# A change to a kernel

A Trainium2 kernel in raw Bass. Each change is traced through the code before it is run; then its result is given, and at the end why.

## The inputs

From the reference program:

~~~python
kernel_name = 'mk_decoder_preln_d1_seqx_r4_39f440'
~~~

The reference program's inputs, by name, type and shape:

~~~text
x: float32 [16, 128, 256]
ctx_1024: float32 [16, 128, 256]
L0_attn_W_qkv: float32 [256, 768]
L0_attn_W_proj: float32 [256, 256]
L0_attn_b_proj: float32 [256]
L0_attn_lambda_q1: float32 [8]
L0_attn_lambda_k1: float32 [8]
L0_attn_lambda_q2: float32 [8]
L0_attn_lambda_k2: float32 [8]
L0_attn_subln_w: float32 [16]
L0_xattn_Wq: float32 [256, 256]
L0_xattn_bq: float32 [256]
L0_xattn_Wk: float32 [256, 256]
L0_xattn_bk: float32 [256]
L0_xattn_Wv: float32 [256, 256]
L0_xattn_bv: float32 [256]
L0_xattn_Wf: float32 [256, 256]
L0_xattn_bf: float32 [256]
L0_ffn_router_w: float32 [256, 16]
L0_ffn_expert_bias: float32 [16]
L0_ffn_shared_w1: float32 [1, 256, 1024]
L0_ffn_shared_w2: float32 [1, 256, 1024]
L0_ffn_shared_w3: float32 [1, 1024, 256]
L0_ffn_routed_w1: float32 [16, 256, 256]
L0_ffn_routed_w2: float32 [16, 256, 256]
L0_ffn_routed_w3: float32 [16, 256, 256]
~~~

## The kernel

This version passes the check below. Parts that the changes do not touch are left out, as marked.

~~~python
from contextlib import ExitStack
import numpy as np
import concourse.bass as bass
from concourse import mybir
ALU = mybir.AluOpType
ACT = mybir.ActivationFunctionType
F32 = mybir.dt.float32
BF16 = mybir.dt.bfloat16
I32 = mybir.dt.int32
U32 = mybir.dt.uint32
AX_X = mybir.AxisListType.X
ds = bass.ds
P = 128
NB, D = 16, 256
T = NB * P
KT = D // P
H, HD = 16, 8
VD = 2 * HD
VP = 32
LAMBDA_INIT = 0.8 - 0.6 * float(np.exp(-0.3 * 12))
EPS = 1e-5
FLT_MAX = float(np.finfo(np.float32).max)
SQ_MAX = (FLT_MAX / VD) ** 0.5 * (1 - 2.0 ** -20)
SUM_MAX = FLT_MAX / VD ** 2
TEMPERATURE = 8.0
NE, RH, SH = 16, 256, 1024
NT = 2 * T // P + NE
ZT, EL = 4, 4
CB = 4
NC = NB // CB
CT = CB * P
PAIRS = [(0, 0), (1, 1), (0, 2), (0, 1), (1, 0), (2, 0)]
Q_RUNS = [(0, 0, 2), (2, 0, 1), (3, 0, 3)]
K_RUNS = [(0, 0, 3), (3, 1, 1), (4, 0, 1), (5, 0, 1)]
FETCHES = len(Q_RUNS) + len(K_RUNS) + 1
HU = H // 2
MU = 2 * HU
UNITS, LEAD = 4, 3
STEPS = 2 * NB
KQ = len(PAIRS) * HD
KM = KQ + 3
FS = SH // P
class Own:
    def __init__(self, eng, sem):
        self.eng, self.sem, self.n = eng, sem, 0
    def mark(self, ins):
        ins.then_inc(self.sem, 1)
        self.n += 1
    def settle(self):
        self.eng.wait_ge(self.sem, self.n)
def decoder_layer(nc, x, ctx_1024, W_qkv, W_proj, b_proj, lq1, lk1, lq2, lk2, subln_w,
# ... lines 52 to 54 left out
    with es:
        def sb(name, shape, dt=F32, stack=es):
            return stack.enter_context(nc.sbuf_tensor(name, shape, dt))
        def sem(name):
            return es.enter_context(nc.semaphore(name))
        ps = es.enter_context(nc.psum_tensor("ps", [P, 8, 512], F32))
        X = sb("X", [P, NB, D])
        ident = sb("ident", [P, P])
# ... lines 63 to 65 left out
        minus_half = sb("minus_half", [P, 64])
        bq_c = sb("bq_c", [P, KT])
        bk_c = sb("bk_c", [P, KT])
        sub_c = sb("sub_c", [P, 1])
        lam = sb("lam", [P, 4, HD])
        lw = sb("lw", [P, 8])
        neg_lam = sb("neg_lam", [P, 1])
# ... lines 73 to 86 left out
        norm = Norm("", sb, 0)
        xT = norm.xT
        p2 = ExitStack()
        Wp = sb("Wp", [P, 2, D], F32, p2)
        WT = {n: sb("WT" + n, [P, KT, D], F32, p2) for n in ("q", "k", "v", "f")}
        Cx = sb("Cx", [P, NB, D], F32, p2)
        bp_b = sb("bp_b", [P, D], F32, p2)
        bv_b = sb("bv_b", [P, D], F32, p2)
        bf_b = sb("bf_b", [P, D], F32, p2)
        zero = sb("zero", [P, D], F32, p2)
        fits = sb("fits", [P, CB * 16], F32, p2)
# ... lines 98 to 104 left out
        Wraw = sb("Wraw", [P, 4, KT, D], F32, p1)
        s2 = ExitStack()
        Qp, Kp = ([sb(f"pack_{n}{u}", [P, MU, 2 * P], BF16, s2) for u in range(UNITS)] for n in "qk")
# ... lines 108 to 113 left out
        OT = sb("OT", [P, 2, 512], F32, s2)
# ... lines 115 to 124 left out
        def wt(name, shape):
            return wts.enter_context(nc.sbuf_tensor(name, shape, F32, side="right"))
# ... lines 127 to 129 left out
        XN = wt("XN", [P, NB, D])
# ... lines 131 to 134 left out
        s3 = ExitStack()
        On = sb("On", [P, CB * 16, VD], F32, s3)
        oT = sb("oT", [P, CB, 2, P], F32, s3)
        xc = sb("xc", [P, CB, D], F32, s3)
        cT = sb("cT", [P, KT, CT], F32, s3)
        qT = sb("qT", [P, KT, CT], F32, s3)
        kT = sb("kT", [P, KT, CT], F32, s3)
        vp = sb("vp", [P, CB, D], F32, s3)
        nm = sb("nm", [P, CB], F32, s3)
        den = sb("den", [P, CB], F32, s3)
        pr_ = sb("pr_", [P, CB, P], F32, s3)
        pT = sb("pT", [P, CB, P], F32, s3)
        coT = sb("coT", [P, CB, KT * P], F32, s3)
        fo = xc
        s3.close()
        p2.close()
# ... lines 151 to 165 left out
        both = sb("both", [P, NB, NE], F32, sr)
        before = sb("before", [P, NB + 1, NE], F32, sr)
        back = sb("back", [P, NE], F32, sr)
        ones = sb("ones", [P, P], F32, sr)
        earlier = sb("earlier", [P, P], F32, sr)
# ... lines 171 to 188 left out
        V = Own(nc.vector, sem("vector_order"))
        G = Own(nc.gpsimd, sem("gpsimd_order"))
        x_in = [sem(f"x_in{c}") for c in range(NC)]
        W_in, later_in, ctx_in = sem("W_qkv_in"), sem("later_in"), sem("ctx_in")
# ... lines 193 to 201 left out
        m_put = [sem(f"max_put{q}") for q in range(4)]
        s_done, exped, valued, pv_done, o_turned, inverted, weighed, combined = (
            sem(n) for n in ("s_done", "exped", "valued", "pv_done", "o_turned", "inverted", "weighed", "combined"))
        wt_turned, wt_put, lam_summed, lam_exped, lam_made, wp_made = (
            sem(n) for n in ("wt_turned", "wt_put", "lam_summed", "lam_exped", "lam_made", "wp_made"))
        o_clipped, o_squared, o_summed, o_eps, o_scaled, bp_added, o_normed = (
            sem(n) for n in ("o_clipped", "o_squared", "o_summed", "o_eps", "o_scaled", "bp_added", "o_normed"))
        ctx_copied, ctx_turned, cT_put, keys_made, kT_put, vals_made, vp_put, o_made = (
            sem(n) for n in ("ctx_copied", "ctx_turned", "cT_put", "keys_made", "kT_put", "vals_made", "vp_put", "o_made"))
        x_added, ctx_added, q_made, qT_put, s_made, nm_made, p_exped, p_normed, p_turned, pT_put = (
            sem(n) for n in ("x_added", "ctx_added", "q_made", "qT_put", "s_made", "nm_made", "p_exped", "p_normed",
                             "p_turned", "pT_put"))
        co_made, coT_put, f_made, fo_put, gelued, x_done = (
            sem(n) for n in ("co_made", "coT_put", "f_made", "fo_put", "gelued", "x_done"))
        zeroed, xT_stored, XN_put = sem("x_slots_zeroed"), sem("xT_stored"), sem("XN_put")
        logits_made, logits_put, sigmoided = sem("logits_made"), sem("logits_put"), sem("sigmoided")
        xT_in = [sem(f"xT_in{c}") for c in range(NC)]
# ... lines 219 to 231 left out
        LATER_WEIGHTS, LATER = 16 * (n_later - UNITS), 16 * n_later
        CLEARED_V, CLEARED_G = 6, 5
        def rows(t, c):
            return t[:, c * CB:(c + 1) * CB, :]
        def attn_of(c):
            return Ob[:, c * CB:(c + 1) * CB, :, :, :, :].rearrange("p b a k i d -> p (b a k i) d")
        def wide2(v):
            return v[:, :].unsqueeze(1).to_broadcast([P, 2, D])
        def wide(v):
            return v[:, :].unsqueeze(1).to_broadcast([P, NB, NE])
        def per_token(v):
            return v.unsqueeze(2).to_broadcast([P, NB, NE])
        def flat(v):
            return v[:, :, :].rearrange("p j e -> p (j e)")
        def tensor_program():
            t = nc.tensor
            def turn(N, n):
                for j in range(CB):
                    t.wait_ge(N.normed, CB * n + j + 1)
                    if n and j == 0:
                        t.wait_ge(N.put, 2 * n)
                    for k in range(KT):
                        lo = (j % 2 * KT + k) * P
                        r = t.transpose(ps[:, N.bank + j // 2, lo:lo + P], N.xn[:, j, k * P:(k + 1) * P], ident[:, :])
                    if j % 2:
                        r.then_inc(N.turned, 1)
            def qkv(c):
                t.wait_ge(norm.put, 2 * (c + 1))
                for f in range(4):
                    if c:
                        t.wait_ge(rests, 4 * (c - 1) + f + 1)
                    for k in range(KT):
                        r = t.matmul(ps[:, 2 + f, :], Wqk[:, k, f, :, :].rearrange("p d m -> p (d m)"), xT[:, k, :],
                                     start=(k == 0), stop=(k == KT - 1))
                    r.then_inc(qk_made, 1)
                for j in range(CB):
                    if c or j >= 2:
                        t.wait_ge(vt_put, CB * c + j - 1)
                    for k in range(KT):
                        r = t.matmul(ps[:, 6 + j % 2, 0:D], xT[:, k, j * P:(j + 1) * P], Wqkv[:, k, 2 * D:3 * D],
                                     start=(k == 0), stop=(k == KT - 1))
                    r.then_inc(v_made, 1)
            def scores(s, g):
                u, lo, n = s // 2 % UNITS, (s % 2) * P, 4 * s + g
                if g == 0:
                    t.wait_ge(packed[u], 16 * FETCHES * (s // 2 // UNITS + 1))
                if n >= 2:
                    t.wait_ge(maxed, n - 1)
                for m in range(4):
                    r = t.matmul(ps[:, g % 2, m * P:(m + 1) * P], Qp[u][0:KM, 4 * g + m, lo:lo + P],
                                 Kp[u][0:KM, 4 * g + m, lo:lo + P], start=True, stop=True)
                r.then_inc(scored, 1)
            def turn_max(s):
                t.wait_ge(parted, s + 1)
                if s:
                    t.wait_ge(m_copied, s)
                t.transpose(ps[:, 7, 0:P // 2].bitcast(BF16), mpart[:, s % 4, :], identb[:, :]).then_inc(m_turned, 1)
            def exps(s, g):
# ... lines 290 to 294 left out
                for hh in range(2):
                    for m in range(2):
                        k = m * HU + 2 * g + hh
                        r = t.matmul(ps[:, 2 + g % 2, (2 * hh + m) * P:(2 * hh + m + 1) * P],
                                     Kp[u][0:KM, k, lo:lo + P], Qp[u][0:KM, k, lo:lo + P], start=True, stop=True)
                r.then_inc(s_done, 1)
            def pv(s, a):
                t.wait_ge(exped, 4 * s + 2 * a + 2)
                t.wait_ge(valued, s + 1)
                if s >= 2:
                    t.wait_ge(o_turned, s - 1)
                for h in range(4):
                    r = t.matmul(ps[VP * h:VP * (h + 1), 5 + s % 2, a * 2 * P:(a + 1) * 2 * P],
                                 Vs[:, s % 4, 4 * a + h, :],
                                 prob[:, (s % 2) * 4 + 2 * a + h // 2, h % 2 * 2 * P:(h % 2 + 1) * 2 * P],
                                 start=True, stop=True, tile_position=(0, VP * h))
                r.then_inc(pv_done, 1)
            def turn_weights():
                t.wait_ge(later_in, LATER)
                for i in range(4):
                    if i == 3:
                        t.wait_ge(wt_put, 3)
                    for e in range(KT):
                        for k in range(KT):
                            r = t.transpose(ps[:, 4 + i % 3, k * D + e * P:k * D + (e + 1) * P],
                                            Wraw[:, i, e, k * P:(k + 1) * P], ident[:, :])
                    r.then_inc(wt_turned, 1)
                t.wait_ge(wt_put, 4)
            def turn_context(c):
                t.wait_ge(ctx_copied, c + 1)
                for j in range(CB):
                    for k in range(KT):
                        lo = (j % 2 * KT + k) * P
                        r = t.transpose(ps[:, 6 + j // 2, lo:lo + P], xc[:, j, k * P:(k + 1) * P], ident[:, :])
                    if j % 2:
                        r.then_inc(ctx_turned, 1)
            def project_keys(c):
                t.wait_ge(cT_put, 2 * (c + 1))
                for e in range(KT):
                    for k in range(KT):
                        r = t.matmul(ps[:, 2 + e, :], WT["k"][:, k, e * P:(e + 1) * P], cT[:, k, :],
                                     start=(k == 0), stop=(k == KT - 1))
                    r.then_inc(keys_made, 1)
            def project_queries(c):
                t.wait_ge(norm.put, 2 * (NC + c + 1))
                if c:
                    t.wait_ge(fo_put, 2 * c)
                for e in range(KT):
                    for k in range(KT):
                        r = t.matmul(ps[:, 4 + e, :], WT["q"][:, k, e * P:(e + 1) * P], xT[:, k, :],
                                     start=(k == 0), stop=(k == KT - 1))
                    r.then_inc(q_made, 1)
            def project_values(c):
                t.wait_ge(kT_put, 2 * (c + 1))
                for j in range(CB):
                    for k in range(KT):
                        r = t.matmul(ps[:, 2 + j // 2, j % 2 * D:(j % 2 + 1) * D], cT[:, k, j * P:(j + 1) * P],
                                     WT["v"][:, k, :], start=(k == 0), stop=(k == KT - 1))
                    if j % 2:
                        r.then_inc(vals_made, 1)
            def project_o(c):
                t.wait_ge(vp_put, 2 * (c + 1))
                t.wait_ge(o_normed, c + 1)
                for j in range(CB):
                    for a in range(2):
                        r = t.matmul(ps[:, 2 + j // 2, j % 2 * D:(j % 2 + 1) * D], oT[:, j, a, :], Wp[:, a, :],
                                     start=(a == 0), stop=(a == 1))
                    if j % 2:
                        r.then_inc(o_made, 1)
            def route_logits(c, bank):
                t.wait_ge(norm3.put, 2 * (c + 1))
                for j in range(CB):
                    for k in range(KT):
                        r = t.matmul(ps[:, bank, j * NE:(j + 1) * NE], norm3.xT[:, k, j * P:(j + 1) * P], Wr[:, k, :],
                                     start=(k == 0), stop=(k == KT - 1))
                r.then_inc(logits_made, 1)
            def cross(c):
                more, route = c < NC - 1, c > 0
                if more:
                    turn_context(c + 1)
                    t.wait_ge(x_added, 2 * (c + 1))
                    project_keys(c + 1)
                if c:
                    t.wait_ge(p_exped, c)
                turn(norm, NC + c)
                project_queries(c)
                if route:
                    turn(norm3, c - 1)
                t.wait_ge(qT_put, 2 * (c + 1))
                t.wait_ge(kT_put, 2 * (c + 1))
                for j in range(CB):
                    for k in range(KT):
                        r = t.matmul(ps[:, 0, j * P:(j + 1) * P], qT[:, k, j * P:(j + 1) * P],
                                     kT[:, k, j * P:(j + 1) * P], start=(k == 0), stop=(k == KT - 1))
                r.then_inc(s_made, 1)
                if route:
                    route_logits(c - 1, 1)
                if more:
                    project_values(c + 1)
                for j in range(CB):
                    t.wait_ge(p_normed, CB * c + j + 1)
                    r = t.transpose(ps[:, 4, j * P:(j + 1) * P], pr_[:, j, :], ident[:, :])
                r.then_inc(p_turned, 1)
                t.wait_ge(pT_put, c + 1)
                t.wait_ge(vp_put, 2 * (c + 1))
                for j in range(CB):
                    for e in range(KT):
                        lo = (j % 2 * KT + e) * P
                        r = t.matmul(ps[:, 6 + j // 2, lo:lo + P], vp[:, j, e * P:(e + 1) * P], pT[:, j, :],
                                     start=True, stop=True)
                    if j % 2:
                        r.then_inc(co_made, 1)
                t.wait_ge(coT_put, 2 * (c + 1))
                for j in range(CB):
                    for k in range(KT):
                        r = t.matmul(ps[:, 4 + j // 2, j % 2 * D:(j % 2 + 1) * D], coT[:, j, k * P:(k + 1) * P],
                                     WT["f"][:, k, :], start=(k == 0), stop=(k == KT - 1))
                    if j % 2:
                        r.then_inc(f_made, 1)
                if more:
                    project_o(c + 1)
            def shared_up(c, f):
                n = FS * c + f
                if f == 0:
                    t.wait_ge(xT_in[c], 16)
                if n >= 2:
                    t.wait_ge(gated, n - 1)
                for w, bank in ((W1s, 2 * (f % 2)), (W2s, 2 * (f % 2) + 1)):
                    for k in range(KT):
                        r = t.matmul(ps[:, bank, :], w[:, k, f * P:(f + 1) * P], xTs[c % 2][:, k, :],
                                     start=(k == 0), stop=(k == KT - 1))
                r.then_inc(up_made, 1)
# ... lines 427 to 486 left out
            for j in range(LEAD):
                for g in range(4):
                    scores(j, g)
                if j == 0:
                    turn_weights()
                if j >= 1:
                    t.wait_ge(identb_made, 1)
                    turn_max(j - 1)
# ... lines 495 to 514 left out
            for c in range(NC):
                cross(c)
            t.wait_ge(shared_in, 48)
            t.wait_ge(fo_put, 2 * NC)
            t.wait_ge(p_exped, NC)
            shared_up(0, 0)
            shared_up(0, 1)
            t.wait_ge(coT_put, 2 * NC)
            turn(norm3, NC - 1)
            shared_up(0, 2)
            route_logits(NC - 1, 5)
# ... lines 526 to 560 left out
        def vector_program():
# ... lines 562 to 593 left out
            def split(c):
                if c < NC - 1:
                    v.wait_ge(x_in[c + 1], 16)
                    stats(norm, c + 1, c + 1)
                for f in range(4):
                    n = 4 * c + f
                    v.wait_ge(firsts, n + 1)
                    if n >= 2:
                        v.wait_ge(thirds, n - 1)
                    v.tensor_tensor(rest[:, f % 2, :], ps[:, 2 + f, :], part[:, 0, f, :], ALU.subtract).then_inc(rests, 1)
                    v.wait_ge(rests, n + 1)
                    if c and f == 0:
                        v.wait_ge(parts_stored, 96 * c)
                    v.tensor_copy(part[:, 1, f, :], rest[:, f % 2, :]).then_inc(seconds, 1)
                    if c < NC - 1 and f == 1:
                        normalize(norm, c + 1, c + 1)
            def max_of(s, g):
                n = 4 * s + g
                if g == 0 and s >= 4:
                    v.wait_ge(parted, s - 3)
                v.wait_ge(scored, n + 1)
                v.tensor_reduce(nmax[:, s % 4, 4 * g:4 * g + 4], ps[:, g % 2, :].rearrange("p (m t) -> p m t", m=4),
                                AX_X, ALU.max, negate=True).then_inc(maxed, 1)
# ... lines 617 to 625 left out
            def prepare_weights():
                v.wait_ge(later_in, LATER)
                for i in range(2):
                    r = v.tensor_tensor(lam[:, 2 * i, :], lam[:, 2 * i, :], lam[:, 2 * i + 1, :], ALU.mult)
                V.mark(r)
                V.settle()
                for i in range(2):
                    r = v.tensor_reduce(lw[:, i:i + 1], lam[:, 2 * i, :], AX_X, ALU.add)
                r.then_inc(lam_summed, 1)
                v.wait_ge(lam_exped, 1)
                V.mark(v.tensor_tensor(lw[:, 4:5], lw[:, 3:4], lw[:, 2:3], ALU.subtract))
                V.settle()
                v.tensor_scalar(neg_lam[:, :], lw[:, 4:5], -LAMBDA_INIT, None, ALU.add).then_inc(lam_made, 1)
                v.tensor_scalar(Wp[:, :, :], Wp[:, :, :], sub_c[:, 0:1], 1.0 - LAMBDA_INIT,
                                ALU.mult, ALU.mult).then_inc(wp_made, 1)
            def clip_o(c):
                v.wait_ge(combined, 2 * CB * (c + 1))
                V.mark(v.tensor_scalar(sq[:, :, :], attn_of(c), 1.0 / VD, SQ_MAX, ALU.mult, ALU.min))
                V.settle()
                v.tensor_scalar(sq[:, :, :], sq[:, :, :], -SQ_MAX, None, ALU.max).then_inc(o_clipped, 1)
# ... lines 646 to 656 left out
            def norm_o(c):
                if c:
                    v.wait_ge(o_scaled, c)
                V.mark(v.tensor_tensor(yo_[:, :], yo_[:, :], fits[:, :], ALU.mult))
                V.settle()
                V.mark(v.tensor_tensor(On[:, :, :], attn_of(c), yo_[:, :].unsqueeze(2).to_broadcast([P, 64, VD]), ALU.mult))
                V.settle()
                v.transpose(oT[:, :, :, :].rearrange("p b a t -> p (b a t)"),
                            On[:, :, :].rearrange("p b d -> p (b d)")).then_inc(o_normed, 1)
            def put_values(c):
                for i in range(2):
                    v.wait_ge(vals_made, 2 * c + i + 1)
                    v.tensor_tensor(vp[:, 2 * i:2 * i + 2, :], ps[:, 2 + i, :].rearrange("p (j d) -> p j d", j=2),
                                    wide2(bv_b), ALU.add).then_inc(vp_put, 1)
            def cross(c):
                more, route = c < NC - 1, c > 0
                for i in range(2):
                    v.wait_ge(o_made, 2 * c + i + 1)
                    v.wait_ge(bp_added, c + 1)
                    xi = X[:, c * CB + 2 * i:c * CB + 2 * i + 2, :]
                    v.tensor_tensor(xi, ps[:, 2 + i, :].rearrange("p (j d) -> p j d", j=2), xi, ALU.add).then_inc(x_added, 1)
                v.wait_ge(x_added, 2 * (c + 1))
                stats(norm, NC + c, c)
                normalize(norm, NC + c, c)
                if route:
                    v.wait_ge(x_done, 2 * c)
                    stats(norm3, c - 1, c - 1)
                if more:
                    clip_o(c + 1)
                if route:
                    if c >= 2:
                        v.wait_ge(XN_put, 16 * (c - 1))
                    normalize(norm3, c - 1, c - 1)
                if more:
                    sum_o(c + 1)
                v.wait_ge(s_made, c + 1)
                V.mark(v.tensor_reduce(nm[:, :], ps[:, 0, :].rearrange("p (j t) -> p j t", j=CB), AX_X, ALU.max, negate=True))
                V.settle()
                v.tensor_scalar(nm[:, :], nm[:, :], 1.0 / TEMPERATURE, None, ALU.mult).then_inc(nm_made, 1)
                if route:
                    v.wait_ge(logits_made, c)
                    v.tensor_copy(score[:, (c - 1) * CB:c * CB, :].rearrange("p j e -> p (j e)"),
                                  ps[:, 1, 0:CB * NE]).then_inc(logits_put, 1)
                v.wait_ge(p_exped, c + 1)
                V.mark(v.reciprocal(den[:, :], den[:, :]))
                V.settle()
                for j in range(CB):
                    v.tensor_scalar(pr_[:, j, :], pr_[:, j, :], den[:, j:j + 1], None, ALU.mult).then_inc(p_normed, 1)
                if more:
                    v.wait_ge(co_made, 2 * (c + 1))
                    put_values(c + 1)
                    norm_o(c + 1)
                for i in range(2):
                    v.wait_ge(f_made, 2 * c + i + 1)
                    v.tensor_tensor(fo[:, 2 * i:2 * i + 2, :], ps[:, 4 + i, :].rearrange("p (j d) -> p j d", j=2),
                                    wide2(bf_b), ALU.add).then_inc(fo_put, 1)
                v.wait_ge(ctx_added, c + 1)
                for i in range(2):
                    v.wait_ge(gelued, 2 * c + i + 1)
                    xi = X[:, c * CB + 2 * i:c * CB + 2 * i + 2, :]
                    v.tensor_tensor(xi, xi, fo[:, 2 * i:2 * i + 2, :], ALU.add).then_inc(x_done, 1)
# ... lines 718 to 795 left out
            def add_routed(c, j):
                b = c * CB + j
                v.scalar_tensor_tensor(X[:, b, :], back_to[0][:, b, :], gate[:, 0, b:b + 1], X[:, b, :],
                                       ALU.mult, ALU.add).then_inc(routed_added, 1)
                v.wait_ge(routed_added, 2 * b + 1)
                v.scalar_tensor_tensor(X[:, b, :], back_to[1][:, b, :], gate[:, 1, b:b + 1], X[:, b, :],
                                       ALU.mult, ALU.add).then_inc(routed_added, 1)
# ... lines 803 to 823 left out
                split(c)
            for j in range(LEAD):
                if j == 1:
                    prepare_weights()
                for g in range(4):
                    max_of(j, g)
            for s in range(STEPS):
# ... lines 831 to 890 left out
                add_routed(3, j)
        def scalar_program():
            a = nc.scalar
            def put_turned(N, n):
                for i in range(2):
                    a.wait_ge(N.turned, 2 * n + i + 1)
                    a.activation(N.xT[:, :, 2 * i * P:2 * (i + 1) * P].rearrange("p k (j t) -> p k j t", j=2),
                                 ps[:, N.bank + i, :].rearrange("p (j k t) -> p k j t", j=2, k=KT),
                                 ACT.Copy).then_inc(N.put, 1)
            def qkv(c):
                for f in range(4):
                    a.wait_ge(qk_made, 4 * c + f + 1)
                    if c and f == 0:
                        a.wait_ge(parts_stored, 96 * c)
                    a.activation(part[:, 0, f, :], ps[:, 2 + f, :], ACT.Copy).then_inc(firsts, 1)
                for j in range(CB):
                    a.wait_ge(v_made, CB * c + j + 1)
                    a.activation(Vt[:, c * CB + j, :, :].rearrange("p h d -> p (h d)"), ps[:, 6 + j % 2, 0:D],
                                 ACT.Copy).then_inc(vt_put, 1)
            def copy_max(s):
                a.wait_ge(m_turned, s + 1)
                if s >= 4:
                    a.wait_ge(m_put[s % 4], 16 * (s // 4))
                a.activation(mT[:, s % 4, :], ps[:, 7, 0:P // 2].bitcast(BF16), ACT.Copy).then_inc(m_copied, 1)
# ... lines 915 to 919 left out
            def square_o(c):
                a.wait_ge(o_clipped, c + 1)
                a.activation(sq[:, :, :], sq[:, :, :], ACT.Square).then_inc(o_squared, 1)
            def put_context(c):
                if c >= 2:
                    a.wait_ge(x_done, 2 * (c - 1))
                a.activation(xc[:, :, :], rows(Cx, c), ACT.Copy).then_inc(ctx_copied, 1)
                for i in range(2):
                    a.wait_ge(ctx_turned, 2 * c + i + 1)
                    a.activation(cT[:, :, 2 * i * P:2 * (i + 1) * P].rearrange("p k (j t) -> p k j t", j=2),
                                 ps[:, 6 + i, :].rearrange("p (j k t) -> p k j t", j=2, k=KT), ACT.Copy).then_inc(cT_put, 1)
            def put_keys(c):
                for e in range(KT):
                    a.wait_ge(keys_made, KT * c + e + 1)
                    a.activation(kT[:, e, :], ps[:, 2 + e, :], ACT.Identity, bias=bk_c[:, e:e + 1]).then_inc(kT_put, 1)
            def cross(c):
                more, route = c < NC - 1, c > 0
                if more:
                    put_context(c + 1)
                put_turned(norm, NC + c)
                if more:
                    square_o(c + 1)
                for e in range(KT):
                    a.wait_ge(q_made, KT * c + e + 1)
                    a.activation(qT[:, e, :], ps[:, 4 + e, :], ACT.Identity, bias=bq_c[:, e:e + 1]).then_inc(qT_put, 1)
                if route:
                    if c >= 2:
                        a.wait_ge(xT_stored, 16 * (c - 1))
                    put_turned(norm3, c - 1)
                a.wait_ge(s_made, c + 1)
                if more:
                    put_keys(c + 1)
                a.wait_ge(nm_made, c + 1)
                for j in range(CB):
                    r = a.activation(pr_[:, j, :], ps[:, 0, j * P:(j + 1) * P], ACT.Exp, scale=1.0 / TEMPERATURE,
                                     bias=nm[:, j:j + 1], accum_out=den[:, j:j + 1])
                r.then_inc(p_exped, 1)
                a.wait_ge(p_turned, c + 1)
                a.activation(pT[:, :, :].rearrange("p b t -> p (b t)"), ps[:, 4, :], ACT.Copy).then_inc(pT_put, 1)
                for i in range(2):
                    a.wait_ge(co_made, 2 * c + i + 1)
                    a.activation(coT[:, 2 * i:2 * i + 2, :].rearrange("p j t -> p (j t)"), ps[:, 6 + i, :],
                                 ACT.Copy).then_inc(coT_put, 1)
                a.wait_ge(fo_put, 2 * (c + 1))
                for i in range(2):
                    a.activation(fo[:, 2 * i:2 * i + 2, :], fo[:, 2 * i:2 * i + 2, :], ACT.Gelu).then_inc(gelued, 1)
            def shared_silu(c, f):
                n = FS * c + f
                a.wait_ge(up_made, n + 1)
                if n >= 2:
                    a.wait_ge(gated, n - 1)
                a.activation(sil[:, f % 2, :], ps[:, 2 * (f % 2), :], ACT.Silu).then_inc(silued, 1)
# ... lines 972 to 995 left out
                qkv(c)
                if c < NC - 1:
                    put_turned(norm, c + 1)
            for i, n in enumerate(("q", "k", "v", "f")):
                a.wait_ge(wt_turned, i + 1)
                a.activation(WT[n][:, :, :], ps[:, 4 + i % 3, :].rearrange("p (k e) -> p k e", k=KT), ACT.Copy).then_inc(wt_put, 1)
            a.wait_ge(lam_summed, 1)
            a.activation(lw[:, 2:4], lw[:, 0:2], ACT.Exp).then_inc(lam_exped, 1)
            copy_max(0)
            copy_max(1)
# ... lines 1006 to 1061 left out
            def split(c):
                if c < NC - 1:
                    scale(norm, c + 1)
                for f in range(4):
                    g.wait_ge(seconds, 4 * c + f + 1)
                    if c and f == 0:
                        g.wait_ge(parts_stored, 96 * c)
                    g.tensor_tensor(part[:, 2, f, :], rest[:, f % 2, :], part[:, 1, f, :], ALU.subtract).then_inc(thirds, 1)
# ... lines 1070 to 1108 left out
            def cross(c):
                scale(norm, NC + c)
                if c:
                    scale(norm3, c - 1)
                g.wait_ge(norm.normed, CB * (NC + c + 1))
                g.tensor_tensor(rows(X, c), rows(X, c), rows(Cx, c), ALU.add).then_inc(ctx_added, 1)
                if c < NC - 1:
                    scale_o(c + 1)
                    add_bias(c + 1)
# ... lines 1118 to 1179 left out
        def sync_program():
# ... lines 1181 to 1184 left out
            def later(dst, src):
                q.dma_start(dst, src).then_inc(later_in, 16)
            def row(w, n):
                return w.rearrange("(o n) -> o n", o=1).to_broadcast([P, n])
# ... lines 1189 to 1205 left out
            def fetch_k(unit):
                fetch(unit, Kp[unit % UNITS], 2 + unit % 2, K_RUNS)
# ... lines 1208 to 1211 left out
            def route_store(c):
                q.wait_ge(norm3.put, 2 * (c + 1))
                q.dma_start(xT_all[c], norm3.xT[:, :, :]).then_inc(xT_stored, 16)
                q.dma_start(rows(XN, c), norm3.xn[:, :, :]).then_inc(XN_put, 16)
            def fetch_xT(c):
                if c >= 2:
                    q.wait_ge(up_made, FS * (c - 1))
                q.wait_ge(xT_stored, 16 * (c + 1))
                q.dma_start(xTs[c % 2][:, :, :], xT_all[c]).then_inc(xT_in[c], 16)
# ... lines 1221 to 1232 left out
            with nc.allow_non_contiguous_dma(reason="short vectors, once"):
                later(bq_c[:, :], bq.rearrange("(t p) -> p t", p=P))
                later(bk_c[:, :], bk.rearrange("(t p) -> p t", p=P))
            for dst, src in ((bp_b, b_proj), (bv_b, bv), (bf_b, bf)):
                later(dst[:, :], row(src, D))
            for i, w in enumerate((lq1, lk1, lq2, lk2)):
                later(lam[:, i, :], row(w, HD))
# ... lines 1240 to 1280 left out
            for n in range(0, NT, ZT):
                q.dma_start(x_slots[n * P:(n + ZT) * P, :].rearrange("(n p) d -> p n d", p=P),
                            zero[:, :].unsqueeze(1).to_broadcast([P, ZT, D])).then_inc(zeroed, 16)
            for c in range(NC - 1):
                route_store(c)
            q.wait_ge(qT_put, 2 * NC)
            q.wait_ge(norm.turned, 2 * 2 * NC)
            fetch_xT(0)
            fetch_xT(1)
# ... lines 1290 to 1314 left out
_INS = ['x', 'ctx_1024', 'L0_attn_W_qkv', 'L0_attn_W_proj', 'L0_attn_b_proj', 'L0_attn_lambda_q1',
# ... lines 1316 to 1319 left out
def scratch(nc):
    return [nc.dram_tensor("qk_parts", (NB // 2, 4, 3, HD, MU, 2 * P), BF16, kind="Internal").ap(),
            nc.dram_tensor("xT_all", (NC, P, KT, CT), F32, kind="Internal").ap(),
            nc.dram_tensor("x_slots", (NT * P, D), F32, kind="Internal").ap(),
            nc.dram_tensor("y_slots", (NT * P, D), F32, kind="Internal").ap()]
def kernel(**inputs):
# ... lines 1326 to 1329 left out
    for name in _INS:
        a = np.ascontiguousarray(inputs[name])
        arrays[f"in_{name}_dram"] = a
        args.append(nc.dram_tensor(f"in_{name}_dram", a.shape, F32, kind="ExternalInput").ap())
    args.append(nc.dram_tensor("out_0_dram", (NB, P, D), F32, kind="ExternalOutput").ap())
# ... lines 1335 to 1339 left out
~~~

## The check

Each version is built for the chip and then run in the instruction-level simulator with its race detector on. The run must end, and the outputs must be finite and agree with the reference within bounds. A version can fail by a data race, a semaphore race, a deadlock, NaN or inf, wrong values, a read of memory that it has not written, or a refusal by the build. The simulator fills memory that was never written with NaN and refuses most reads of bytes that still belong to an earlier tile.

## Change 1, to the kernel above

~~~diff
--- before.py
+++ after.py
@@ -66,6 +66,7 @@
         minus_half = sb("minus_half", [P, 64])
         bq_c = sb("bq_c", [P, KT])
         bk_c = sb("bk_c", [P, KT])
+        bv_c = sb("bv_c", [P, KT])
         sub_c = sb("sub_c", [P, 1])
         lam = sb("lam", [P, 4, HD])
         lw = sb("lw", [P, 8])
@@ -88,10 +89,12 @@
         xT = norm.xT
         p2 = ExitStack()
         Wp = sb("Wp", [P, 2, D], F32, p2)
-        WT = {n: sb("WT" + n, [P, KT, D], F32, p2) for n in ("q", "k", "v", "f")}
+        WfT, A_T, M_T = (sb(n, [P, KT, D], F32, p2) for n in ("WfT", "A_T", "M_T"))
+        kb_c = sb("kb_c", [P, KT], F32, p2)
+        lift = sb("lift", [P, KT], F32, p2)
+        bv_x = sb("bv_x", [P, KT, P], F32, p2)
         Cx = sb("Cx", [P, NB, D], F32, p2)
         bp_b = sb("bp_b", [P, D], F32, p2)
-        bv_b = sb("bv_b", [P, D], F32, p2)
         bf_b = sb("bf_b", [P, D], F32, p2)
         zero = sb("zero", [P, D], F32, p2)
         fits = sb("fits", [P, CB * 16], F32, p2)
@@ -137,14 +140,12 @@
         oT = sb("oT", [P, CB, 2, P], F32, s3)
         xc = sb("xc", [P, CB, D], F32, s3)
         cT = sb("cT", [P, KT, CT], F32, s3)
-        qT = sb("qT", [P, KT, CT], F32, s3)
         kT = sb("kT", [P, KT, CT], F32, s3)
         vp = sb("vp", [P, CB, D], F32, s3)
         nm = sb("nm", [P, CB], F32, s3)
         den = sb("den", [P, CB], F32, s3)
         pr_ = sb("pr_", [P, CB, P], F32, s3)
         pT = sb("pT", [P, CB, P], F32, s3)
-        coT = sb("coT", [P, CB, KT * P], F32, s3)
         fo = xc
         s3.close()
         p2.close()
@@ -202,17 +203,17 @@
         m_put = [sem(f"max_put{q}") for q in range(4)]
         s_done, exped, valued, pv_done, o_turned, inverted, weighed, combined = (
             sem(n) for n in ("s_done", "exped", "valued", "pv_done", "o_turned", "inverted", "weighed", "combined"))
-        wt_turned, wt_put, lam_summed, lam_exped, lam_made, wp_made = (
-            sem(n) for n in ("wt_turned", "wt_put", "lam_summed", "lam_exped", "lam_made", "wp_made"))
+        lifted, wf_turned, wf_put, a_made, a_put, b_made, b_put, m_made, m_put_ = (
+            sem(n) for n in ("lifted", "wf_turned", "wf_put", "a_made", "a_put", "b_made", "b_put", "m_made", "m_put"))
+        lam_summed, lam_exped, lam_made, wp_made = (
+            sem(n) for n in ("lam_summed", "lam_exped", "lam_made", "wp_made"))
         o_clipped, o_squared, o_summed, o_eps, o_scaled, bp_added, o_normed = (
             sem(n) for n in ("o_clipped", "o_squared", "o_summed", "o_eps", "o_scaled", "bp_added", "o_normed"))
         ctx_copied, ctx_turned, cT_put, keys_made, kT_put, vals_made, vp_put, o_made = (
             sem(n) for n in ("ctx_copied", "ctx_turned", "cT_put", "keys_made", "kT_put", "vals_made", "vp_put", "o_made"))
-        x_added, ctx_added, q_made, qT_put, s_made, nm_made, p_exped, p_normed, p_turned, pT_put = (
-            sem(n) for n in ("x_added", "ctx_added", "q_made", "qT_put", "s_made", "nm_made", "p_exped", "p_normed",
-                             "p_turned", "pT_put"))
-        co_made, coT_put, f_made, fo_put, gelued, x_done = (
-            sem(n) for n in ("co_made", "coT_put", "f_made", "fo_put", "gelued", "x_done"))
+        x_added, ctx_added, s_made, nm_made, p_exped, p_turned, pT_put = (
+            sem(n) for n in ("x_added", "ctx_added", "s_made", "nm_made", "p_exped", "p_turned", "pT_put"))
+        f_made, fo_put, gelued, x_done = (sem(n) for n in ("f_made", "fo_put", "gelued", "x_done"))
         zeroed, xT_stored, XN_put = sem("x_slots_zeroed"), sem("xT_stored"), sem("XN_put")
         logits_made, logits_put, sigmoided = sem("logits_made"), sem("logits_put"), sem("sigmoided")
         xT_in = [sem(f"xT_in{c}") for c in range(NC)]
@@ -235,8 +236,6 @@
             return t[:, c * CB:(c + 1) * CB, :]
         def attn_of(c):
             return Ob[:, c * CB:(c + 1) * CB, :, :, :, :].rearrange("p b a k i d -> p (b a k i) d")
-        def wide2(v):
-            return v[:, :].unsqueeze(1).to_broadcast([P, 2, D])
         def wide(v):
             return v[:, :].unsqueeze(1).to_broadcast([P, NB, NE])
         def per_token(v):
@@ -278,8 +277,8 @@
                 if n >= 2:
                     t.wait_ge(maxed, n - 1)
                 for m in range(4):
-                    r = t.matmul(ps[:, g % 2, m * P:(m + 1) * P], Qp[u][0:KM, 4 * g + m, lo:lo + P],
-                                 Kp[u][0:KM, 4 * g + m, lo:lo + P], start=True, stop=True)
+                    r = t.matmul(ps[:, g % 2, m * P:(m + 1) * P], Qp[u][:, 4 * g + m, lo:lo + P],
+                                 Kp[u][:, 4 * g + m, lo:lo + P], start=True, stop=True)
                 r.then_inc(scored, 1)
             def turn_max(s):
                 t.wait_ge(parted, s + 1)
@@ -296,7 +295,7 @@
                     for m in range(2):
                         k = m * HU + 2 * g + hh
                         r = t.matmul(ps[:, 2 + g % 2, (2 * hh + m) * P:(2 * hh + m + 1) * P],
-                                     Kp[u][0:KM, k, lo:lo + P], Qp[u][0:KM, k, lo:lo + P], start=True, stop=True)
+                                     Kp[u][:, k, lo:lo + P], Qp[u][:, k, lo:lo + P], start=True, stop=True)
                 r.then_inc(s_done, 1)
             def pv(s, a):
                 t.wait_ge(exped, 4 * s + 2 * a + 2)
@@ -309,17 +308,35 @@
                                  prob[:, (s % 2) * 4 + 2 * a + h // 2, h % 2 * 2 * P:(h % 2 + 1) * 2 * P],
                                  start=True, stop=True, tile_position=(0, VP * h))
                 r.then_inc(pv_done, 1)
-            def turn_weights():
+            def multiply_weights():
                 t.wait_ge(later_in, LATER)
-                for i in range(4):
-                    if i == 3:
-                        t.wait_ge(wt_put, 3)
+                for e in range(KT):
+                    for k in range(KT):
+                        r = t.transpose(ps[:, 4, k * D + e * P:k * D + (e + 1) * P],
+                                        Wraw[:, 3, e, k * P:(k + 1) * P], ident[:, :])
+                r.then_inc(wf_turned, 1)
+                t.wait_ge(lifted, 1)
+                for k in range(KT):
                     for e in range(KT):
-                        for k in range(KT):
-                            r = t.transpose(ps[:, 4 + i % 3, k * D + e * P:k * D + (e + 1) * P],
-                                            Wraw[:, i, e, k * P:(k + 1) * P], ident[:, :])
-                    r.then_inc(wt_turned, 1)
-                t.wait_ge(wt_put, 4)
+                        r = t.matmul(ps[:, 5, k * D:(k + 1) * D], Wraw[:, 1, e, k * P:(k + 1) * P], Wraw[:, 0, e, :],
+                                     start=(e == 0), stop=(e == KT - 1))
+                r.then_inc(a_made, 1)
+                for e in range(KT):
+                    for k in range(KT):
+                        r = t.matmul(ps[:, 6, e:e + 1], Wraw[:, 0, k, e * P:(e + 1) * P], bk_c[:, k:k + 1],
+                                     start=(k == 0), stop=(k == KT - 1))
+                t.wait_ge(wf_put, 1)
+                for e in range(KT):
+                    r = t.matmul(ps[:, 6, D:2 * D], bv_x[:, e, :], WfT[:, e, :], start=(e == 0), stop=(e == KT - 1))
+                r.then_inc(b_made, 1)
+                for k in range(KT):
+                    for e in range(KT):
+                        r = t.matmul(ps[:, 4, k * D:(k + 1) * D], Wraw[:, 2, e, k * P:(k + 1) * P], WfT[:, e, :],
+                                     start=(e == 0), stop=(e == KT - 1))
+                r.then_inc(m_made, 1)
+                t.wait_ge(a_put, 1)
+                t.wait_ge(b_put, 2)
+                t.wait_ge(m_put_, 1)
             def turn_context(c):
                 t.wait_ge(ctx_copied, c + 1)
                 for j in range(CB):
@@ -332,24 +349,15 @@
                 t.wait_ge(cT_put, 2 * (c + 1))
                 for e in range(KT):
                     for k in range(KT):
-                        r = t.matmul(ps[:, 2 + e, :], WT["k"][:, k, e * P:(e + 1) * P], cT[:, k, :],
+                        r = t.matmul(ps[:, 2 + e, :], A_T[:, k, e * P:(e + 1) * P], cT[:, k, :],
                                      start=(k == 0), stop=(k == KT - 1))
                     r.then_inc(keys_made, 1)
-            def project_queries(c):
-                t.wait_ge(norm.put, 2 * (NC + c + 1))
-                if c:
-                    t.wait_ge(fo_put, 2 * c)
-                for e in range(KT):
-                    for k in range(KT):
-                        r = t.matmul(ps[:, 4 + e, :], WT["q"][:, k, e * P:(e + 1) * P], xT[:, k, :],
-                                     start=(k == 0), stop=(k == KT - 1))
-                    r.then_inc(q_made, 1)
             def project_values(c):
                 t.wait_ge(kT_put, 2 * (c + 1))
                 for j in range(CB):
                     for k in range(KT):
                         r = t.matmul(ps[:, 2 + j // 2, j % 2 * D:(j % 2 + 1) * D], cT[:, k, j * P:(j + 1) * P],
-                                     WT["v"][:, k, :], start=(k == 0), stop=(k == KT - 1))
+                                     M_T[:, k, :], start=(k == 0), stop=(k == KT - 1))
                     if j % 2:
                         r.then_inc(vals_made, 1)
             def project_o(c):
@@ -377,40 +385,30 @@
                 if c:
                     t.wait_ge(p_exped, c)
                 turn(norm, NC + c)
-                project_queries(c)
                 if route:
                     turn(norm3, c - 1)
-                t.wait_ge(qT_put, 2 * (c + 1))
+                t.wait_ge(norm.put, 2 * (NC + c + 1))
                 t.wait_ge(kT_put, 2 * (c + 1))
                 for j in range(CB):
                     for k in range(KT):
-                        r = t.matmul(ps[:, 0, j * P:(j + 1) * P], qT[:, k, j * P:(j + 1) * P],
+                        r = t.matmul(ps[:, 0, j * P:(j + 1) * P], xT[:, k, j * P:(j + 1) * P],
                                      kT[:, k, j * P:(j + 1) * P], start=(k == 0), stop=(k == KT - 1))
                 r.then_inc(s_made, 1)
                 if route:
                     route_logits(c - 1, 1)
                 if more:
                     project_values(c + 1)
-                for j in range(CB):
-                    t.wait_ge(p_normed, CB * c + j + 1)
+                t.wait_ge(p_exped, c + 1)
+                if c:
+                    t.wait_ge(fo_put, CB * c)
+                for j in range(CB):
                     r = t.transpose(ps[:, 4, j * P:(j + 1) * P], pr_[:, j, :], ident[:, :])
                 r.then_inc(p_turned, 1)
                 t.wait_ge(pT_put, c + 1)
                 t.wait_ge(vp_put, 2 * (c + 1))
                 for j in range(CB):
-                    for e in range(KT):
-                        lo = (j % 2 * KT + e) * P
-                        r = t.matmul(ps[:, 6 + j // 2, lo:lo + P], vp[:, j, e * P:(e + 1) * P], pT[:, j, :],
-                                     start=True, stop=True)
-                    if j % 2:
-                        r.then_inc(co_made, 1)
-                t.wait_ge(coT_put, 2 * (c + 1))
-                for j in range(CB):
-                    for k in range(KT):
-                        r = t.matmul(ps[:, 4 + j // 2, j % 2 * D:(j % 2 + 1) * D], coT[:, j, k * P:(k + 1) * P],
-                                     WT["f"][:, k, :], start=(k == 0), stop=(k == KT - 1))
-                    if j % 2:
-                        r.then_inc(f_made, 1)
+                    t.matmul(ps[:, 4 + j // 2, j % 2 * D:(j % 2 + 1) * D], pT[:, j, :], vp[:, j, :],
+                             start=True, stop=True).then_inc(f_made, 1)
                 if more:
                     project_o(c + 1)
             def shared_up(c, f):
@@ -487,8 +485,8 @@
             for j in range(LEAD):
                 for g in range(4):
                     scores(j, g)
-                if j == 0:
-                    turn_weights()
+                if j == 1:
+                    multiply_weights()
                 if j >= 1:
                     t.wait_ge(identb_made, 1)
                     turn_max(j - 1)
@@ -515,11 +513,10 @@
             for c in range(NC):
                 cross(c)
             t.wait_ge(shared_in, 48)
-            t.wait_ge(fo_put, 2 * NC)
+            t.wait_ge(fo_put, CB * NC)
             t.wait_ge(p_exped, NC)
             shared_up(0, 0)
             shared_up(0, 1)
-            t.wait_ge(coT_put, 2 * NC)
             turn(norm3, NC - 1)
             shared_up(0, 2)
             route_logits(NC - 1, 5)
@@ -638,6 +635,22 @@
                 v.tensor_scalar(neg_lam[:, :], lw[:, 4:5], -LAMBDA_INIT, None, ALU.add).then_inc(lam_made, 1)
                 v.tensor_scalar(Wp[:, :, :], Wp[:, :, :], sub_c[:, 0:1], 1.0 - LAMBDA_INIT,
                                 ALU.mult, ALU.mult).then_inc(wp_made, 1)
+            def lift_queries():
+                v.wait_ge(later_in, LATER)
+                V.mark(v.tensor_reduce(lift[:, :], Wraw[:, 0, :, :], AX_X, ALU.add))
+                V.settle()
+                V.mark(v.tensor_tensor(lift[:, :], bq_c[:, :], lift[:, :], ALU.subtract))
+                V.settle()
+                V.mark(v.tensor_scalar(lift[:, :], lift[:, :], 1.0 / D, None, ALU.mult))
+                V.settle()
+                v.tensor_copy(bv_x[:, :, :], bv_c[:, :].unsqueeze(2).to_broadcast([P, KT, P]))
+                for e in range(KT):
+                    r = v.tensor_scalar(Wraw[:, 0, e, :], Wraw[:, 0, e, :], lift[:, e:e + 1], None, ALU.add)
+                r.then_inc(lifted, 1)
+            def put_biases():
+                v.wait_ge(b_made, 1)
+                v.tensor_copy(kb_c[:, :], ps[:, 6, 0:KT]).then_inc(b_put, 1)
+                v.tensor_tensor(bf_b[:, :], ps[:, 6, D:2 * D], bf_b[:, :], ALU.add).then_inc(b_put, 1)
             def clip_o(c):
                 v.wait_ge(combined, 2 * CB * (c + 1))
                 V.mark(v.tensor_scalar(sq[:, :, :], attn_of(c), 1.0 / VD, SQ_MAX, ALU.mult, ALU.min))
@@ -666,8 +679,8 @@
             def put_values(c):
                 for i in range(2):
                     v.wait_ge(vals_made, 2 * c + i + 1)
-                    v.tensor_tensor(vp[:, 2 * i:2 * i + 2, :], ps[:, 2 + i, :].rearrange("p (j d) -> p j d", j=2),
-                                    wide2(bv_b), ALU.add).then_inc(vp_put, 1)
+                    v.tensor_copy(vp[:, 2 * i:2 * i + 2, :],
+                                  ps[:, 2 + i, :].rearrange("p (j d) -> p j d", j=2)).then_inc(vp_put, 1)
             def cross(c):
                 more, route = c < NC - 1, c > 0
                 for i in range(2):
@@ -701,15 +714,12 @@
                 V.mark(v.reciprocal(den[:, :], den[:, :]))
                 V.settle()
                 for j in range(CB):
-                    v.tensor_scalar(pr_[:, j, :], pr_[:, j, :], den[:, j:j + 1], None, ALU.mult).then_inc(p_normed, 1)
+                    v.wait_ge(f_made, CB * c + j + 1)
+                    v.scalar_tensor_tensor(fo[:, j, :], ps[:, 4 + j // 2, j % 2 * D:(j % 2 + 1) * D], den[:, j:j + 1],
+                                           bf_b[:, :], ALU.mult, ALU.add).then_inc(fo_put, 1)
                 if more:
-                    v.wait_ge(co_made, 2 * (c + 1))
                     put_values(c + 1)
                     norm_o(c + 1)
-                for i in range(2):
-                    v.wait_ge(f_made, 2 * c + i + 1)
-                    v.tensor_tensor(fo[:, 2 * i:2 * i + 2, :], ps[:, 4 + i, :].rearrange("p (j d) -> p j d", j=2),
-                                    wide2(bf_b), ALU.add).then_inc(fo_put, 1)
                 v.wait_ge(ctx_added, c + 1)
                 for i in range(2):
                     v.wait_ge(gelued, 2 * c + i + 1)
@@ -824,6 +834,9 @@
                 split(c)
             for j in range(LEAD):
                 if j == 1:
+                    lift_queries()
+                if j == 2:
+                    put_biases()
                     prepare_weights()
                 for g in range(4):
                     max_of(j, g)
@@ -891,12 +904,12 @@
                 add_routed(3, j)
         def scalar_program():
             a = nc.scalar
-            def put_turned(N, n):
+            def put_turned(N, n, plus=0.0):
                 for i in range(2):
                     a.wait_ge(N.turned, 2 * n + i + 1)
                     a.activation(N.xT[:, :, 2 * i * P:2 * (i + 1) * P].rearrange("p k (j t) -> p k j t", j=2),
                                  ps[:, N.bank + i, :].rearrange("p (j k t) -> p k j t", j=2, k=KT),
-                                 ACT.Copy).then_inc(N.put, 1)
+                                 ACT.Copy, bias=plus).then_inc(N.put, 1)
             def qkv(c):
                 for f in range(4):
                     a.wait_ge(qk_made, 4 * c + f + 1)
@@ -931,17 +944,14 @@
             def put_keys(c):
                 for e in range(KT):
                     a.wait_ge(keys_made, KT * c + e + 1)
-                    a.activation(kT[:, e, :], ps[:, 2 + e, :], ACT.Identity, bias=bk_c[:, e:e + 1]).then_inc(kT_put, 1)
+                    a.activation(kT[:, e, :], ps[:, 2 + e, :], ACT.Identity, bias=kb_c[:, e:e + 1]).then_inc(kT_put, 1)
             def cross(c):
                 more, route = c < NC - 1, c > 0
                 if more:
                     put_context(c + 1)
-                put_turned(norm, NC + c)
+                put_turned(norm, NC + c, 1.0)
                 if more:
                     square_o(c + 1)
-                for e in range(KT):
-                    a.wait_ge(q_made, KT * c + e + 1)
-                    a.activation(qT[:, e, :], ps[:, 4 + e, :], ACT.Identity, bias=bq_c[:, e:e + 1]).then_inc(qT_put, 1)
                 if route:
                     if c >= 2:
                         a.wait_ge(xT_stored, 16 * (c - 1))
@@ -956,11 +966,7 @@
                 r.then_inc(p_exped, 1)
                 a.wait_ge(p_turned, c + 1)
                 a.activation(pT[:, :, :].rearrange("p b t -> p (b t)"), ps[:, 4, :], ACT.Copy).then_inc(pT_put, 1)
-                for i in range(2):
-                    a.wait_ge(co_made, 2 * c + i + 1)
-                    a.activation(coT[:, 2 * i:2 * i + 2, :].rearrange("p j t -> p (j t)"), ps[:, 6 + i, :],
-                                 ACT.Copy).then_inc(coT_put, 1)
-                a.wait_ge(fo_put, 2 * (c + 1))
+                a.wait_ge(fo_put, CB * (c + 1))
                 for i in range(2):
                     a.activation(fo[:, 2 * i:2 * i + 2, :], fo[:, 2 * i:2 * i + 2, :], ACT.Gelu).then_inc(gelued, 1)
             def shared_silu(c, f):
@@ -996,9 +1002,9 @@
                 qkv(c)
                 if c < NC - 1:
                     put_turned(norm, c + 1)
-            for i, n in enumerate(("q", "k", "v", "f")):
-                a.wait_ge(wt_turned, i + 1)
-                a.activation(WT[n][:, :, :], ps[:, 4 + i % 3, :].rearrange("p (k e) -> p k e", k=KT), ACT.Copy).then_inc(wt_put, 1)
+            for tile, bank, made, put in ((WfT, 4, wf_turned, wf_put), (A_T, 5, a_made, a_put), (M_T, 4, m_made, m_put_)):
+                a.wait_ge(made, 1)
+                a.activation(tile[:, :, :], ps[:, bank, :].rearrange("p (k e) -> p k e", k=KT), ACT.Copy).then_inc(put, 1)
             a.wait_ge(lam_summed, 1)
             a.activation(lw[:, 2:4], lw[:, 0:2], ACT.Exp).then_inc(lam_exped, 1)
             copy_max(0)
@@ -1233,7 +1239,8 @@
             with nc.allow_non_contiguous_dma(reason="short vectors, once"):
                 later(bq_c[:, :], bq.rearrange("(t p) -> p t", p=P))
                 later(bk_c[:, :], bk.rearrange("(t p) -> p t", p=P))
-            for dst, src in ((bp_b, b_proj), (bv_b, bv), (bf_b, bf)):
+                later(bv_c[:, :], bv.rearrange("(t p) -> p t", p=P))
+            for dst, src in ((bp_b, b_proj), (bf_b, bf)):
                 later(dst[:, :], row(src, D))
             for i, w in enumerate((lq1, lk1, lq2, lk2)):
                 later(lam[:, i, :], row(w, HD))
@@ -1283,7 +1290,7 @@
                             zero[:, :].unsqueeze(1).to_broadcast([P, ZT, D])).then_inc(zeroed, 16)
             for c in range(NC - 1):
                 route_store(c)
-            q.wait_ge(qT_put, 2 * NC)
+            q.wait_ge(s_made, NC)
             q.wait_ge(norm.turned, 2 * 2 * NC)
             fetch_xT(0)
             fetch_xT(1)
~~~

### Trace

1. Hunks in order.
- Tiles: adds `bv_c`, `WfT`, `A_T`, `M_T`, `kb_c`, `lift`, `bv_x`; drops `WT`, `bv_b`, `qT`, `coT`.
- Semaphores: adds the wf/a/b/m pairs and `lifted`; drops `wt_*`, `q_made`, `qT_put`, `p_normed`, `co_made`, `coT_put`.
- `scores`/`exps`: partitions `0:KM` become `:`.
- `turn_weights` becomes `multiply_weights` (banks 4, 5, 6), moved from j==0 to j==1.
- Keys use `A_T`, values `M_T`; `project_queries` goes; scores read `xT`.
- `pr_` transposes wait `p_exped` and `fo_put`; one matmul per j into banks 4/5 increments `f_made`.
- Vector: `lift_queries`, `put_biases`, plain `put_values`, per-j normalisation into `fo`.
- Scalar: `put_turned(..., plus)`, `kb_c` bias, three weight copies.
- Sync: `bv_c` load; `s_made` replaces `qT_put`.

2. Is the algebra right? lift l = (bq − Wq·1)/D is added to each row of Wq, and xT holds x+1. Then (Wq + l)(x+1) = Wq x + Wq·1 + l·sum(x) + D·l = Wq x + bq, if the normalised row sums to zero. The inside of `normalize` is left out; a plain layer norm gives that. `A_T[cin, qin]` = sum over out of Wk[out,cin]·Wq[out,qin], and `project_keys` contracts cin. `kb_c` is Wq'ᵀ bk with qin on partitions. `M_T[cin,out]` contracts v's output through `WfT`. The bias is `bv_x`ᵀ·`WfT` plus `bf_b`. Softmax division commutes with the final matmul. Shapes agree.

3. Accumulation groups. Bank 5: k=0 finishes both e before k=1 starts. Bank 6: column 0 finishes, then column 1, then D:2D. Bank 4 for M starts after `t.wait_ge(wf_put, 1)`, so ACT has read bank 4 into `WfT`. A later `start` clears bits of finished groups only. Closed.

4. Startup deadlock? DVE: max_of(0,*), lift, max_of(1,*), put_biases, prepare. PE: scores(1,2), n=6, waits maxed 5, given by max_of(1,0) after lift, which needs only `later_in`. scores(1,3) waits maxed 6. Then `lifted`=1 is met; ACT gives wf_put; b_made=1; DVE reaches put_biases after scored 8, already given. b_put=2, a_put=1, m_put_=1 follow. ACT then waits lam_summed, made in prepare after put_biases. No cycle.

5. `lift_queries` hazards. Each write of `lift` is followed by `V.settle()` before the next read. `bv_x` and Wraw row 0 have no own increment, but the last tensor_scalar carries `lifted`; the Trainium skill calls VectorE's queue strict FIFO, and `lam_summed` covers two instructions the same way. PE reads Wraw[0] only after lifted. Nothing reads `bv_x` before lifted either. `later_in` total: bv_b out, bv_c in, so the count is unchanged.

6. `kb_c` reader: ACT put_keys after keys_made, from PE, which waited b_put 2. `bf_b` reader on DVE waits f_made from the same PE stream. Ordered.

7. Full partitions in scores: KM = 48+3 = 51; now 128 rows are read. Who writes rows 51..127 of Qp/Kp? Rows 48..50 must be filled before scores, and `CLEARED_V, CLEARED_G = 6, 5` point to clears, but those lines are left out. The extent cannot be told; it stays an open risk.

8. Removed `norm.put` wait before `turn(norm3, c-1)`. Does norm3 share banks 0/1? The removed `wait_ge(coT_put, 2 * NC)` in front of `turn(norm3, NC - 1)` guarded banks 6/7, which suggests norm3 is there. In cross(1), banks 6/7 hold turned context, and project_keys(2) waited cT_put 6. In cross(3) the last occupant is turn(norm3,1), with route_logits(1) having waited norm3.put 4. The bank 0 score matmuls wait norm.put 2(NC+c+1). Closed on that reading.

9. xT overwrite: score matmuls of c read xT; ACT rewrites it after norm.turned for NC+c+1, from transposes later in PE's order. MATMULs complete in program order per the Trainium skill, so the read is finished. Sync's `s_made` ≥ 4 means xT's last reader is done.

10. Bank 4 handovers. c=0: transposes after p_exped 1. c=1: also fo_put 4; c=3: fo_put 12, meaning the earlier DVE reads of banks 4/5 are done. pT_put c+1 precedes f matmuls, so ACT's read of bank 4 is over.

11. Now the f matmuls against DVE. PE: `t.matmul(ps[:, 4 + j // 2, j % 2 * D:(j % 2 + 1) * D], ...).then_inc(f_made, 1)`. DVE: `v.wait_ge(f_made, CB * c + j + 1)`, then reads the same slice. c=0, j=0: PE writes bank 4 columns 0..255, f_made=1. DVE passes and reads bank 4, 128 partitions. PE has no wait between j=0 and j=1, so it next writes bank 4 columns 256..511. Does anything order the j=0 read with the j=1 write? f_made 1 orders only the first matmul before the read; PE's next fo_put wait is at the next chunk's transposes. Nothing closes it.

12. Do disjoint columns save it? No: the Trainium skill on PSUM says a TensorE write and a VectorE read in one bank and quadrant collide even at disjoint columns, raise an error and mostly give the reader wrong data. The removed form incremented only `if j % 2`, after the bank was finished, and DVE read it whole. The same pattern recurs for j=2/3 in bank 5, and for c=1..3. DVE may be late on `p_exped` and the reciprocal, yet PE must also pass through p_turned and pT_put, so DVE is normally already waiting at f_made when j=0 lands.

13. Rest: `vp` rewrite for c+1 comes after DVE's f_made waits; `den` is rewritten after nm_made of c+1; `fo`=`xc` is written after turn_context(c+1) in PE order. `scalar_tensor_tensor` has one PSUM tensor input. Space shrinks: p2 by about 2 KiB, s3 by 8 KiB.

14. Weighing: the unordered same-bank pair in step 11 stands on printed lines in every chunk. The 128-row reads depend on unseen clears. Whether the detector judges by bank or by bytes is the remaining doubt; the check lists a bank conflict as a race. The forecast is a PSUM bank conflict between the f matmul for j=1 and DVE's read for j=0.

Verdict before the run: it fails with a data race (chance of passing: 42 in 100).

### Result

The version failed with a data race.

~~~text
PsumBankConflict: PSUM bank conflict (core 0): DVE READ(ps) and the earlier PE WRITE(ps) both use PSUM bank 4, partitions 0-31, and nothing orders them: the earlier instruction is PE instruction #1496 and engine DVE is only synchronized with PE instructions through #1495.
Prior Instruction I-2196 :  PE Matmult out=[dt.float32@ps_set+2304:[[4096, 128], [1, 256]]] in=[dt.float32@vp_set+256:[[1024, 128], [1, 256]], dt.float32@pT_set+128:[[512, 128], [1, 128]]] start_tensor_calc=True stop_tensor_calc=True tile_size=(128, 128) tile_position=(0, 0)  update:S[f_made]++1
Current Instruction I-6289 : DVE TensorScalarPtr wait:S[f_made]>=1 out=[dt.float32@xc_set:[[1024, 128], [1, 256]]] in=[dt.float32@ps_set+2048:[[4096, 128], [1, 256]], dt.float32@den_set:[[4, 128], [1, 1]], dt.float32@bf_b_set:[[256, 128], [1, 256]]] op0=AluOpType.mult reverse0=False op1=AluOpType.add reverse1=False apply_transpose=False is_tensor_scalar_addr=False is_scalar_tensor_tensor=True is_tensor_tensor_scan=False negate_second_output=False  update:S[fo_put]++1
~~~

## Trying a fix

Steps 11 and 12 found this fault: the wait `f_made` >= 1 covers PE #1495, the j=0 matmul. PE #1496, writing at `ps_set+2304` (bank 4, columns 256 to 511), is j=1; DVE reads from `ps_set+2048`. Increment once per finished bank and wait with `2 * c + j // 2 + 1`.

~~~diff
--- before.py
+++ after.py
@@ -408,6 +408,8 @@
                 t.wait_ge(vp_put, 2 * (c + 1))
                 for j in range(CB):
-                    t.matmul(ps[:, 4 + j // 2, j % 2 * D:(j % 2 + 1) * D], pT[:, j, :], vp[:, j, :],
-                             start=True, stop=True).then_inc(f_made, 1)
+                    r = t.matmul(ps[:, 4 + j // 2, j % 2 * D:(j % 2 + 1) * D], pT[:, j, :], vp[:, j, :],
+                                 start=True, stop=True)
+                    if j % 2:
+                        r.then_inc(f_made, 1)
                 if more:
                     project_o(c + 1)
@@ -715,5 +717,5 @@
                 V.settle()
                 for j in range(CB):
-                    v.wait_ge(f_made, CB * c + j + 1)
+                    v.wait_ge(f_made, 2 * c + j // 2 + 1)
                     v.scalar_tensor_tensor(fo[:, j, :], ps[:, 4 + j // 2, j % 2 * D:(j % 2 + 1) * D], den[:, j:j + 1],
                                            bf_b[:, :], ALU.mult, ALU.add).then_inc(fo_put, 1)
~~~

DVE now enters bank 4 after both of its matmuls and bank 5 after its own two; the next chunk's writes wait for `fo_put`. `f_made` ends at 8 with matching waits, and its last increment still covers every read of `vp` before `put_values`. No wait cycle appears. Left-out overlays in the space that `qT` and `coT` gave up, and the rounding of the folded weights, remain as risks, so passing is likely rather than sure. Chance of passing: 72 in 100.

The patched version passed the check.

The run confirms that the unordered pair in `cross` is gone and that nothing hidden behind it fails the check; the patched version was not run on a chip. The patch cures the fault and gives up only the per-matmul release of DVE. Keeping the four increments and waiting for `CB * c + 2 * (j // 2) + 2` would give the same order. The two hunks were tested together, and neither is proven alone.

## Why change 1 failed

The deciding rule is in the Trainium skill's PSUM page: two engines must not use one bank and quadrant together, and disjoint columns do not help.

Before the change `f_made` rose only under `if j % 2`, so DVE read a bank after its last matmul, and the next chunk's writes to banks 4 and 5 waited for `fo_put`.

A chip would be exposed too: the skill reports a collision error and mostly wrong data for the reader.

The trace in hindsight. The forecast was right, and its cause is the reported one. Step 11 decided it, and step 12 gave the rule. One clause is false: step 14 says that the check lists a bank conflict as a race, but the only races that the printed check names are a data race and a semaphore race; it is the result that counts the bank conflict as a data race. The result settles step 14's doubt: the detector judges by bank, since the columns were disjoint. Step 7 rested on left-out lines for rows 51..127 of `Qp` and `Kp`. The patched version keeps the 128-row reads and passes, so the check found no fault there. Step 8 guessed the banks of `norm3`, and step 2 assumed a plain layer norm; the lines that rest on both stand unchanged in the patched version. The recounts agree: maxed 5 and 6, scored 8, fo_put 4 and 12, p2 smaller by 2032 bytes and s3 by 8192.

To carry over. When a semaphore increment moves from once per PSUM bank to once per matmul, check whether a later matmul that nothing orders after the read writes the bank and quadrant that the released reader is reading; disjoint columns do not separate them.
